# A change to a kernel

A Trainium2 kernel in raw Bass. Each change is traced through the code before it is run; then its result is given, and at the end why.

## The inputs

From the reference program:

~~~python
kernel_name = 'mk_seq_postln_d1_jaxref_r4_eec7fc'
_drawn_inputs = setup_inputs
def setup_inputs(seed: int=0):
    np.random.seed(seed)
    _w = jnp.asarray
    def _L0_attn_setup():
        import jax, jax.numpy as jnp
        import numpy as np
        B, T, C = (2, 512, 256)
        N_HEAD = 16
        HEAD_DIM = C // N_HEAD
        ATTN_MODE = 'local'
        LOCAL_ATTN_CTX = 64
        def build_mask(n, attn_mode, local_attn_ctx):
            i = jnp.arange(n)[:, None]
            j = jnp.arange(n)[None, :]
            causal = j <= i
            if attn_mode == 'all':
                return causal
            if attn_mode == 'local':
                return causal & (j >= i - local_attn_ctx)
            if attn_mode == 'strided':
                return causal & (j % local_attn_ctx == 0)
            raise ValueError(attn_mode)
        key = jax.random.key(seed)
        k1, k2, k3 = jax.random.split(key, 3)
        s = 0.02
        return {'x': jax.random.normal(k1, (B, T, C), dtype=jnp.float32), 'W_attn': jax.random.normal(k2, (C, 3 * C), dtype=jnp.float32) * s, 'b_attn': jnp.zeros((3 * C,), dtype=jnp.float32), 'W_proj': jax.random.normal(k3, (C, C), dtype=jnp.float32) * s, 'b_proj': jnp.zeros((C,), dtype=jnp.float32)}
    _L0_attn_in = _L0_attn_setup()
    def _L0_ffn_setup():
        import jax, jax.numpy as jnp
        import numpy as np
        LN_EPS = 1e-12
        key = jax.random.key(seed)
        ks = jax.random.split(key, 8)
        B, S, H, I, E = (4, 512, 256, 1024, 8)
        sH = 1.0 / np.sqrt(H)
        sI = 1.0 / np.sqrt(I)
        return {'hidden_states': jax.random.normal(ks[0], (B, S, H), dtype=jnp.float32), 'Wr': jax.random.uniform(ks[1], (E, H), jnp.float32, -sH, sH), 'W1': jax.random.uniform(ks[2], (E, H, I), jnp.float32, -sH, sH), 'b1': jax.random.uniform(ks[3], (E, I), jnp.float32, -sH, sH), 'Wo': jax.random.uniform(ks[4], (I, H), jnp.float32, -sI, sI), 'bo': jax.random.uniform(ks[5], (H,), jnp.float32, -sI, sI), 'gamma': jnp.ones((H,), jnp.float32), 'beta': jnp.zeros((H,), jnp.float32)}
    _L0_ffn_in = _L0_ffn_setup()
    _d = {'L0_attn_x': _L0_attn_in['x'], 'L0_attn_W_attn': _L0_attn_in['W_attn'], 'L0_attn_b_attn': _L0_attn_in['b_attn'], 'L0_attn_W_proj': _L0_attn_in['W_proj'], 'L0_attn_b_proj': _L0_attn_in['b_proj'], 'L0_ffn_Wr': _L0_ffn_in['Wr'], 'L0_ffn_W1': _L0_ffn_in['W1'], 'L0_ffn_b1': _L0_ffn_in['b1'], 'L0_ffn_Wo': _L0_ffn_in['Wo'], 'L0_ffn_bo': _L0_ffn_in['bo'], 'L0_ffn_gamma': _L0_ffn_in['gamma'], 'L0_ffn_beta': _L0_ffn_in['beta']}
    _x0 = _d['L0_attn_x']
    _d['L0_attn_x'] = jax.random.normal(jax.random.fold_in(jax.random.key(seed), 1), (2, 2048, 256), dtype=_x0.dtype)
    del _x0
    return _d
def setup_inputs(seed=0):
    import zlib
    import numpy as np
    out = dict(_drawn_inputs(seed))
    spreads = {'L0_attn_b_attn': (0.0, 0.1),
     'L0_attn_b_proj': (0.0, 0.1),
     'L0_ffn_gamma': (1.0, 0.2),
     'L0_ffn_beta': (0.0, 0.1)}
    factors = {'L0_attn_W_attn': 3.177, 'L0_ffn_b1': 8.0, 'L0_ffn_bo': 5.907}
    for name, (base, spread) in spreads.items():
        noise = np.random.default_rng([zlib.crc32(name.encode()), seed]).standard_normal(out[name].shape)
        drawn = base * np.exp(spread * noise) if base else spread * noise
        out[name] = jnp.asarray(drawn.astype(out[name].dtype))
    for name, factor in factors.items():
        out[name] = (out[name] * factor).astype(out[name].dtype)
    return out
~~~

## The kernel

This version passes the check below. Parts that the changes do not touch are left out, as marked.

~~~python
import concourse.bass as bass
from concourse import mybir
from contextlib import ExitStack
def attention_then_routed_ffn(
    nc: bass.Bass,
    x: bass.AP,
    w_attn: bass.AP,
    b_attn: bass.AP,
    w_proj: bass.AP,
    b_proj: bass.AP,
    w_router: bass.AP,
    w1: bass.AP,
    b1: bass.AP,
    w_out: bass.AP,
    b_out: bass.AP,
    gamma: bass.AP,
    beta: bass.AP,
    out: bass.AP,
):
    f32, f16, bf16 = mybir.dt.float32, mybir.dt.float16, mybir.dt.bfloat16
    i32 = mybir.dt.int32
    ALU = mybir.AluOpType
    ACT = mybir.ActivationFunctionType
    AX = mybir.AxisListType
    P = 128
    B, T, C = x.shape
    E, _, I = w1.shape
    N = B * T
    HEADS = 16
    HD = C // HEADS
    BLK = 64
    SCALE = float(HD) ** -0.5
    TILES = N // P
    SEQ = T // P
    CC = C // P
    PAIRS = HEADS // 2
    STRIPS = PAIRS // CC
    UNITS_T = CC * 2
    STACK = 3 * HD
    MROWS = STACK + BLK
    ALIGNED = 2 * STACK
    LEAD = 4
    VRING = 4
    VW = 3 * HD
    IC = I // P
    HALF = P // 2
    MIXED = E // 2
    SLOT_TILES = TILES + MIXED
    ENTRIES = TILES + 2 * MIXED
    SOURCES = 3 * E
    WHOLE = (N - E * (P - 1)) // P
    REGION = N + P
    SLOTS = E * REGION + E * P
    W_UP = 64.0
    W_DOWN = 1.0 / W_UP
    DEN = 1.0 / 256
    EPS_OUTER, EPS_FFN = 1e-5, 1e-12
    ONE, MASKED = 32768.0, -65504.0
    SHUT = -1e30
    ROW = C + 1
    NO_TOKEN = 1 << 20
    UNITS = E * CC
# ... lines 63 to 66 left out
    slots = nc.dram_tensor("slots", [SLOTS, ROW], f32, kind="Internal").ap()
    qk_s = nc.dram_tensor("qk_s", [2, TILES // 2, P, 3, CC, 2 * P], f16, kind="Internal").ap()
    PARTS = ((0, 0, 1), (0, 1, 0))
    def wait(eng, sem, count):
        if not isinstance(count, int) or count > 0:
            eng.wait_ge(sem, count)
    ctx = ExitStack()
    with ctx:
        def sb(name, shape, dt):
            return ctx.enter_context(nc.sbuf_tensor(name, shape, dt))
        def sem(name):
            return ctx.enter_context(nc.semaphore(name))
# ... lines 79 to 83 left out
        w1s = [sb(f"w1_{s}", [P, UNITS, I], f16) for s in ("hi", "lo")]
        w1_in = sb("w1_in", [P, I], f32)
# ... lines 86 to 101 left out
        shut = sb("shut", [1, P], bf16)
        sel = sb("sel", [P, 2 * UNITS_T, 32], f32)
        spread = sb("spread", [P, UNITS_T, P], f16)
        before = sb("before", [P, P], bf16)
        ones_b = sb("ones_b", [P, P], bf16)
# ... lines 107 to 117 left out
        probs = sb("probs", [P, UNITS_T, STRIPS, 2, BLK], f32)
# ... lines 119 to 134 left out
        x1T = sb("x1T", [P, CC, P], f32)
# ... lines 136 to 175 left out
        room_t = wa_in[0:1, :, :].rearrange("p k c -> p (k c)")
        def room_table(at, shape):
            a, b = shape
            return room_t[:, at:at + a * b].rearrange("p (a b) -> p a b", b=b)
# ... lines 180 to 202 left out
        rs_b = sb("rs_b", [P, 1], f32)
        ps = ctx.enter_context(nc.psum_tensor("ps", [P, 8, 512], f32))
        def ps_x(t):
            return ps[:, 0 if t >= LEAD else 4 + t % 2, 0:CC * P].rearrange("p (k t) -> p k t", k=CC)
        def ps_qk(t):
            return ps[:, 6 if t < LEAD and t % 2 else 0, :].rearrange("p (w m t) -> p w m t", w=2, m=CC)
        ps_x1 = ps[:, 1, 0:CC * P].rearrange("p (k t) -> p k t", k=CC)
        ps_proj = ps[:, 1, 0:C]
        ps_v = ps[:, 1, 0:C]
        ps_s = [ps[:, 2 + k, :] for k in range(2)]
        ps_t = [ps[:, 4 + k, :] for k in range(2)]
        ps_num = ps[:, 6, 0:UNITS_T * BLK].rearrange("p (u q) -> p u q", u=UNITS_T)
        ps_den = ps[:, 6, 448:448 + BLK]
        ps_rden = ps[:, 7, 0:UNITS_T * BLK].rearrange("p (u q) -> p u q", u=UNITS_T)
        ps_lg = ps[:, 7, 0:E]
        ps_rank = ps[:, 7, 0:2 * E]
        ps_mx = ps[0:P - ALIGNED, 2, 0:P].bitcast(bf16).rearrange("p (e m n) -> p e m n", e=2, m=CC)
        ps_h = [ps[:, 2 * k:2 * k + 2, :] for k in range(2)]
        ps_y = [ps[:, 4 + k, 0:C] for k in range(2)]
        ps_sx = [ps[:, 6 + k, 0:CC * P].rearrange("p (k t) -> p k t", k=CC) for k in range(2)]
        qk_w_ld, v_w_ld, attn_w_ld = sem("qk_w_ld"), sem("v_w_ld"), sem("attn_w_ld")
        small_ld, ffn_w_ld = sem("small_ld"), sem("ffn_w_ld")
# ... lines 225 to 231 left out
        w1_ld = [sem(f"w1_ld{k}") for k in range(2)]
# ... lines 233 to 243 left out
        s_done, mx_done, mxT_done, mxT_out = sem("s_done"), sem("mx_done"), sem("mxT_done"), sem("mxT_out")
        st_done, exp_done, pv_done = sem("st_done"), sem("exp_done"), sem("pv_done")
# ... lines 246 to 249 left out
        x1_done, number_done, x1T_done, x1T_out = sem("x1_done"), sem("number_done"), sem("x1T_done"), sem("x1T_out")
        lg_done, lg_out = sem("lg_done"), sem("lg_out")
        w1h_done, w1l_done = sem("w1h_done"), sem("w1l_done")
# ... lines 253 to 268 left out
        QK_LOADS, ATTN_LOADS, SMALL_LOADS, FFN_LOADS = 2, 3, 2, 4
        QK_STORES, ROW_STORES = 6, 3
        N_CONSTS = 1
        def apart(eng):
            eng.wait_ge(attn_w_ld, 16 * ATTN_LOADS)
        def a_tile(t):
            return 0 <= t < TILES
        def upto(t):
            return min(t + 1, TILES)
        FIRST, LAST = -LEAD, TILES + 3
        def unit(step):
            return step % CC, step // CC, 2 * (step % CC) + step // CC
        def stack_loads(g):
            return sum(4 + 2 * (n > 0) for n in range(g % 2, g + 1, 2))
        def turned(it):
            if it < 0:
                return range(min(it + LEAD + (it > FIRST), LEAD), min(it + LEAD + 2, LEAD))
            return range(it + LEAD, min(it + LEAD + 1, TILES))
        WO_AT, WO_PIECES = 8, 4
        def wo_piece(it):
            n = it - WO_AT
            return slice(n * IC // WO_PIECES, (n + 1) * IC // WO_PIECES) if 0 <= n < WO_PIECES else None
        def first_block(t, b):
            return b == 0 and t % SEQ == 0
        def walk_slots(body):
            last = SLOT_TILES - 1
            for j in range(-2, last + 3):
                body(j, j % 2, j + 2 <= last, 0 <= j + 1 <= last, 0 <= j <= last, 0 <= j - 1 <= last, 0 <= j - 2 <= last)
        def entries(t):
            return [t] if t < TILES else [2 * t - TILES, 2 * t - TILES + 1]
        def landed(t):
            return sum(len(entries(n)) for n in range(t % 2, t + 1, 2))
        block = ctx.enter_context(nc.Block())
        @block.sync
        def _(sp):
# ... lines 304 to 313 left out
            def constant_rows(k):
                sp.dma_start(qs[k][1:ALIGNED:2, :, :],
                             ident_w[0:STACK, :].unsqueeze(1).broadcast_to([STACK, HEADS, 2 * P])).then_inc(rows_st[k], 16)
                sp.dma_start(qs[k][ALIGNED:MROWS, :, :],
                             ident_w[STACK:BLK, :].unsqueeze(1).broadcast_to([BLK - STACK, HEADS, 2 * P]))\
                    .then_inc(rows_st[k], 16)
                sp.dma_start(ks[k][1:ALIGNED:2, :, :, :].rearrange("p b h n -> p (b h) n"),
                             mask_w[STACK:ALIGNED, :].unsqueeze(1).broadcast_to([ALIGNED - STACK, 2 * HEADS, 2 * P]))\
                    .then_inc(rows_st[k], 16)
# ... lines 323 to 325 left out
            def stack_sources(g):
                return (qk_s[w, g].rearrange("(h d) j m n -> (d j) h m n", d=HD) for w in range(2))
            def windows(g, m, new):
                k = g % 2
                dst = ks[k][0:ALIGNED:2, 0, :, :].rearrange("r (h m) n -> r h m n", m=CC)[:, :, m, :]
                sp.dma_start(dst[:, :, BLK:2 * P], new[:, :, m, 0:2 * P - BLK]).then_inc(stack_ld[k], 16)
                if g > 0:
                    prev = qk_s[1, g - 1].rearrange("(h d) j m n -> (d j) h m n", d=HD)
                    sp.dma_start(dst[:, :, 0:BLK], prev[:, :, m, 2 * P - BLK:2 * P]).then_inc(stack_ld[k], 16)
            def stacks_begin(g):
                k = g % 2
                sp.wait_ge(qk_st[k], 16 * QK_STORES * (g // 2 + 1))
                wait(sp, st_done, 4 * (2 * g - 2))
                q, new = stack_sources(g)
                sp.dma_start(qs[k][0:ALIGNED:2, :, :].rearrange("r (h m) n -> r h (m n)", m=CC),
                             q.rearrange("r h m n -> r h (m n)")).then_inc(stack_ld[k], 16)
                windows(g, 0, new)
            def stacks_end(g):
                k = g % 2
                q, new = stack_sources(g)
                windows(g, 1, new)
                sp.dma_start(ks[k][0:ALIGNED:2, 1, :, :].rearrange("r (h m) n -> r h (m n)", m=CC),
                             new.rearrange("r h m n -> r h (m n)")).then_inc(stack_ld[k], 16)
            for it in range(FIRST, LAST + 1):
# ... lines 350 to 360 left out
                if a_tile(n):
                    cols = slice(n % 2 * I // 2, (n % 2 + 1) * I // 2)
                    wait(sp, w1l_done, n - 1)
                    sp.dma_start(w1_in[:, cols], w1_units[n // 2][:, cols]).then_inc(w1_ld[n % 2], 16)
                n = it + LEAD + 2
                if a_tile(n) and n > 2:
# ... lines 367 to 387 left out
                if n % 2 == 1 and a_tile(n):
                    g = n // 2
                    for part in range(2):
                        sp.wait_ge(qkl_done if part else qkh_done, n + 1)
                        for w in range(2):
                            for term in range(3):
# ... lines 394 to 400 left out
            def rows_of(dst, t, first, last, landing):
                n = P // len(entries(t))
                for k, entry in enumerate(entries(t)):
                    at = sp.value_load(base[0:1, entry:entry + 1], min_val=0, max_val=SLOTS - n)
                    sp.dma_start(dst[k * n:(k + 1) * n, :], slots[bass.ds(at, n), first:last]).then_inc(landing, 16)
            rows_of(xa[0], 0, 0, C, xa_ld[0])
            rows_of(xa[1], 1, 0, C, xa_ld[1])
# ... lines 408 to 410 left out
            for j in range(SLOT_TILES):
# ... lines 412 to 426 left out
                if 0 <= e < E:
                    at = sp.value_load(pad_at[0:1, e:e + 1], min_val=0, max_val=SLOTS - P)
                    sp.dma_start(slots[bass.ds(at, P), :], fill[:, :]).then_inc(pad_st, 16)
            sp.wait_ge(out_st[0], 16 * ((SLOT_TILES + 1) // 2))
            sp.wait_ge(out_st[1], 16 * (SLOT_TILES // 2))
# ... lines 432 to 434 left out
            def link(ins):
                step[0] += 1
                ins.then_inc(consts_step, 1)
                pool.wait_ge(consts_step, step[0])
# ... lines 439 to 511 left out
            def count_up(out, pattern, base=0):
                return nc.gpsimd.iota(out, pattern=pattern, base=base, channel_multiplier=0,
                                      allow_small_or_imprecise_dtypes=True)
# ... lines 515 to 559 left out
            def body3(j, p, load, up, down, norm, emit):
                if emit:
                    apart(pool)
                    pool.wait_ge(fin_done, j - 1)
                    pool.wait_ge(number_out, j - 1)
                    nc.gpsimd.indirect_dma_start(
                        out=out_rows, out_offset=bass.IndirectOffsetOnAxis(ap=token_i[p][:, :], axis=0),
                        in_=fin[p], in_offset=None, bounds_check=N - 1, oob_is_err=False)\
                        .then_inc(out_st[p], 16)
                if norm:
                    pool.wait_ge(mva_done, j)
                    wait(pool, z_done, j - 1)
                    nc.gpsimd.tensor_tensor(ve_a[:, :], mv_a[:, 1:2], eps_ffn[:, :], ALU.add)\
                        .then_inc(vea_done, 1)
                    pool.wait_ge(vea_done, j)
                    nc.gpsimd.tensor_tensor(rs_a[:, :], ve_a[:, :], power[:, :], ALU.pow)\
                        .then_inc(rsa_done, 1)
                if down:
                    pool.wait_ge(xr_ld[p], 16 * landed(j))
                    wait(pool, y2_done, j - 1)
                    nc.gpsimd.tensor_tensor(xbo[p], xr[p], bo[:, :], ALU.add).then_inc(xbo_done, 1)
                    wait(pool, z_done, j - 1)
                    nc.gpsimd.tensor_tensor(xbe[p], xr[p], bet[:, :], ALU.add).then_inc(xbe_done, 1)
                if norm:
                    pool.wait_ge(mvb_done, j)
                    wait(pool, fin_done, j - 1)
                    nc.gpsimd.tensor_tensor(ve_b[:, :], mv_b[:, 1:2], eps_outer[:, :], ALU.add)\
                        .then_inc(veb_done, 1)
                    pool.wait_ge(veb_done, j)
                    nc.gpsimd.tensor_tensor(rs_b[:, :], ve_b[:, :], power[:, :], ALU.pow)\
                        .then_inc(rsb_done, 1)
            walk_slots(body3)
        @block.scalar
        def _(act):
            act.dma_start(wr_in[:, :], w_router).then_inc(small_ld, 16)
            act.dma_start(b1_in[:, :], b1.rearrange("e (k p) -> (e k) p", p=P)).then_inc(small_ld, 16)
            act.wait_ge(qk_w_ld, 16 * QK_LOADS)
            nc.scalar.activation(wa[0][:, :, 0:2 * C], wa_in[:, :, 0:2 * C], ACT.Copy, scale=W_UP).then_inc(whi_done, 1)
            act.wait_ge(bqk_clear, 1)
            nc.scalar.activation(bqk[0:1, :], bqk_in[:, :], ACT.Copy, scale=W_UP).then_inc(whi_done, 1)
            def window_rows(k, b):
                heads = ks[k][ALIGNED:P, b, :, :].rearrange("r (i e m) (t n) -> r i e m t n", e=2, m=CC, t=2)
                for e in range(2):
                    for t in range(2):
                        last = nc.scalar.activation(heads[:, :, e, :, t, :], last_rows[:, b, :, :, :], ACT.Copy)
                last.then_inc(window_done[k], 1)
            for it in range(FIRST, LAST + 1):
                def exps(step):
                    u = unit(step)[2]
                    if it == step == 0:
                        for k in range(2):
                            act.wait_ge(rows_st[k], 16 * ROW_STORES)
                    act.wait_ge(st_done, 4 * it + step + 1)
                    wait(act, pv_done, 4 * it + step - 3)
                    nc.scalar.activation(probs[:, u, :, :, :], ps_t[step % 2].rearrange("p (i e q) -> p i e q", i=STRIPS, e=2),
                                         ACT.Exp, scale=SCALE).then_inc(exp_done, 1)
                def maxima_rows(b):
                    q = qs[it // 2 % 2][ALIGNED:P, :, it % 2 * P + b * BLK:it % 2 * P + b * BLK + BLK]
                    nc.scalar.activation(q.rearrange("p (i h) n -> p i h n", i=STRIPS),
                                         ps_mx.rearrange("p e m n -> p (e m) n").unsqueeze(1)
                                         .broadcast_to([P - ALIGNED, STRIPS, 2 * CC, BLK]),
                                         ACT.Copy, scale=1.0 / ONE).then_inc(mxT_out, 1)
                new, old, routed = it + LEAD, it - 2, it - 3
                for t in turned(it):
                    act.wait_ge(xT_done, t + 1)
                    wait(act, v_done, t - 3)
                    nc.scalar.activation(xT[t % 4][0][:, :, :], ps_x(t), ACT.Copy).then_inc(xh_done, 1)
                if a_tile(routed):
                    act.wait_ge(lg_done, routed + 1)
                    wait(act, onehot_done, routed)
                    nc.scalar.activation(logits[:, :], ps_lg, ACT.Copy).then_inc(lg_out, 1)
                if it == FIRST + 1:
                    act.wait_ge(v_w_ld, 16)
                    nc.scalar.activation(wa[0][:, :, 2 * C:3 * C], wa_in[:, :, 2 * C:3 * C], ACT.Copy, scale=W_UP)\
                        .then_inc(whi_done, 1)
                if it == FIRST + 2:
                    act.wait_ge(setupT_done, 1)
                    nc.scalar.activation(wrT[:, :, :], ps[:, 1, 0:CC * E].rearrange("p (k e) -> p k e", k=CC), ACT.Copy)
                    nc.scalar.activation(b1T[:, :], ps[:, 1, P:P + E * IC], ACT.Copy).then_inc(setupT_out, 1)
                    act.wait_ge(attn_w_ld, 16 * ATTN_LOADS)
                    nc.scalar.activation(bv_up[:, :], bv[:, :], ACT.Copy, scale=W_UP).then_inc(bvup_done, 1)
                if it == FIRST + 3:
                    nc.scalar.activation(wp[0][:, :, :], wp_in, ACT.Copy, scale=W_UP).then_inc(whi_done, 1)
                if wo_piece(it):
                    act.wait_ge(ffn_w_ld, 16 * FFN_LOADS)
# ... lines 645 to 654 left out
                if a_tile(n):
                    act.wait_ge(rdenT_done, n + 1)
                    wait(act, att_done, n)
                    nc.scalar.activation(rdenT[:, :, :], ps_rden, ACT.Copy).then_inc(rdenT_out, 1)
                if cur:
                    exps(1)
                if a_tile(new):
                    act.wait_ge(qk_done, new + 1)
                    wait(act, qk_st[new // 2 % 2], 16 * QK_STORES * (new // 4))
                    nc.scalar.activation(qk[new // 2 % 2][0][:, :, :, new % 2 * P:new % 2 * P + P].rearrange("p w m t -> p (w m) t"),
                                         ps_qk(new).rearrange("p w m t -> p (w m) t"), ACT.Copy, scale=W_DOWN)\
                        .then_inc(qkh_done, 1)
                if it == FIRST + 1:
                    act.wait_ge(last_done, 1)
                    window_rows(0, 0)
                if it == FIRST + 2:
                    window_rows(0, 1)
                if it == FIRST + 3:
                    window_rows(1, 0)
                    window_rows(1, 1)
                if cur:
                    exps(2)
                    exps(3)
                    piece, cols = it // 2, slice(it % 2 * I // 2, (it % 2 + 1) * I // 2)
                    act.wait_ge(w1_ld[it % 2], 16 * (it // 2 + 1))
                    nc.scalar.activation(w1s[0][:, piece, cols], w1_in[:, cols], ACT.Copy, scale=W_UP)\
                        .then_inc(w1h_done, 1)
                if a_tile(old):
                    act.wait_ge(x1T_done, old + 1)
                    wait(act, lg_done, old)
                    nc.scalar.activation(x1T[:, :, :], ps_x1, ACT.Copy).then_inc(x1T_out, 1)
            def body3(j, p, load, up, down, norm, emit):
                if load:
                    act.wait_ge(sT_done, j + 3)
                    wait(act, h_done, 2 * j + 2)
                    nc.scalar.activation(sT[p][0][:, :, :], ps_sx[p], ACT.Copy).then_inc(sh_done, 1)
                if up:
                    if j + 1 == TILES:
                        act.wait_ge(slots_known, 2)
                    owners = [act.value_load(expert[0:1, n:n + 1], min_val=0, max_val=E - 1) for n in entries(j + 1)]
                    width = P // len(owners)
                    wait(act, hl_done, 2 * j)
                    for half in range(2):
                        act.wait_ge(h_done, 2 * j + 3 + half)
                        ics = range(half * IC // 2, (half + 1) * IC // 2)
                        for ic in ics:
                            col = (ic % (IC // 2)) * P
                            for n, e in enumerate(owners):
                                last = nc.scalar.activation(
                                    g[1 - p][:, ic, n * width:(n + 1) * width],
                                    ps_h[1 - p][:, half, col + n * width:col + (n + 1) * width], ACT.Gelu,
                                    bias=b1T[:, bass.ds(e * IC + ic, 1)], scale=W_DOWN)
                        last.then_inc(g_done, 1)
                        act.wait_ge(g_done, 2 * j + 3 + half)
                        wait(act, ffn_done, j)
                        nc.scalar.activation(h[1 - p][0][:, ics[0]:ics[-1] + 1, :],
                                             g[1 - p][:, ics[0]:ics[-1] + 1, :], ACT.Copy).then_inc(hh_done, 1)
            nc.scalar.activation(table_in[:, :], zero[0:1, :], ACT.Gelu)
            act.wait_ge(slots_known, 1)
            walk_slots(body3)
        @block.vector
        def _(dve):
            dve.wait_ge(ident_done, 1)
            nc.vector.tensor_reduce(less[:, :], ident[:, 1:P:4], AX.X, ALU.add).then_inc(less_step, 1)
            dve.wait_ge(less_step, 1)
            nc.vector.tensor_scalar(less[:, :], less[:, :], -1.0, None, ALU.mult).then_inc(less_step, 1)
            dve.wait_ge(less_step, 2)
# ... lines 722 to 726 left out
            dve.wait_ge(whi_done, 2)
            nc.vector.scalar_tensor_tensor(bqk[32:33, :], bqk_in[:, :], W_UP, bqk[0:1, :],
                                           ALU.mult, ALU.subtract).then_inc(wlo_done, 1)
            for it in range(FIRST, LAST + 1):
                def maxima(step):
                    if not a_tile(it):
                        return
                    u = unit(step)[2]
                    dve.wait_ge(s_done, 4 * it + step + 1)
                    wait(dve, mxT_done, it - 1)
                    at = MROWS - ALIGNED + STRIPS * u
                    nc.vector.tensor_reduce(mx[it % 2][:, at:at + STRIPS],
                                            ps_s[step % 2].rearrange("p (i k) -> p i k", k=P), AX.X, ALU.max)\
                        .then_inc(mx_done, 1)
                new, done, old, routed = it + LEAD, it - 1, it - 2, it - 3
                maxima(0)
                maxima(1)
                if a_tile(old):
                    dve.wait_ge(proj_done, old + 1)
                    dve.wait_ge(xrb_done, old + 1)
                    wait(dve, x1_done, old)
                    nc.vector.scalar_tensor_tensor(y[:, :], ps_proj, W_DOWN, xres[old % 2][:, :],
                                                   ALU.mult, ALU.add).then_inc(y_done, 1)
                    dve.wait_ge(y_done, old + 1)
                    nc.vector.bn_stats(stats[:, :], y[:, :]).then_inc(bn_done, 1)
                    apart(dve)
                    dve.wait_ge(bn_done, old + 1)
                    wait(dve, rstd_done, old)
                    nc.vector.bn_aggr(meanvar[:, :], stats[:, :]).then_inc(mv_done, 1)
                for t in turned(it):
# ... lines 757 to 784 left out
                if a_tile(old):
                    dve.wait_ge(rstd_done, old + 1)
                    wait(dve, x1T_done, old - 1)
                    wait(dve, disp_st[old % 2], 16 * (old // 2))
                    nc.vector.tensor_scalar(row[old % 2][:, 0:C], y[:, :], meanvar[:, 0:1], rstd[:, :],
                                            ALU.subtract, ALU.mult).then_inc(x1_done, 1)
                if a_tile(routed):
                    dve.wait_ge(lg_out, routed + 1)
                    nc.vector.tensor_reduce(top[:, :], logits[:, :], AX.X, ALU.max).then_inc(top_done, 1)
                    dve.wait_ge(top_done, routed + 1)
                    nc.vector.scalar_tensor_tensor(pick[:, :], logits[:, :], top[:, :], desc[:, :],
                                                   ALU.is_equal, ALU.mult).then_inc(pick_done, 1)
                    dve.wait_ge(pick_done, routed + 1)
                    nc.vector.tensor_reduce(first[:, :], pick[:, :], AX.X, ALU.max).then_inc(first_done, 1)
                    dve.wait_ge(first_done, routed + 1)
                    wait(dve, rank_done, routed)
                    nc.vector.tensor_scalar(onehot[:, :], desc[:, :], first[:, :], None, ALU.is_equal)\
                        .then_inc(onehot_done, 1)
                if a_tile(done):
                    piece, cols = done // 2, slice(done % 2 * I // 2, (done % 2 + 1) * I // 2)
                    dve.wait_ge(w1h_done, done + 1)
                    nc.vector.scalar_tensor_tensor(w1s[1][:, piece, cols], w1_in[:, cols], W_UP,
                                                   w1s[0][:, piece, cols], ALU.mult, ALU.subtract)\
# ... lines 808 to 820 left out
                if a_tile(routed):
# ... lines 822 to 830 left out
                    dve.wait_ge(placed_done, routed + 1)
                    nc.vector.tensor_reduce(slot_f[:, :], placed[:, :], AX.X, ALU.add).then_inc(slotf_done, 1)
                    apart(dve)
                    dve.wait_ge(slotf_done, routed + 1)
# ... lines 835 to 851 left out
            def link(ins):
                step[0] += 1
                ins.then_inc(table_step, 1)
                dve.wait_ge(table_step, step[0])
# ... lines 856 to 874 left out
            def place_runs(number, passed, skips, a, b):
                n = b - a
                link(nc.vector.tensor_tensor(passed, number.unsqueeze(2).broadcast_to([1, n, SOURCES]),
                                             upto_s[:, 1:SOURCES + 1].unsqueeze(1).broadcast_to([1, n, SOURCES]), ALU.is_ge))
                link(nc.vector.tensor_tensor(skips, passed, skip[:, :].unsqueeze(1).broadcast_to([1, n, SOURCES]), ALU.mult))
                link(nc.vector.tensor_reduce(offset[:, a:b], skips, AX.X, ALU.add))
                link(nc.vector.scalar_tensor_tensor(base_f[:, a:b], number, float(P), offset[:, a:b], ALU.mult, ALU.add))
            def name_experts(passed, a, b):
                link(nc.vector.tensor_reduce(expert_f[:, a:b], passed[:, :, 0:SOURCES - 1], AX.X, ALU.add))
                for n in (E, 2 * E):
                    link(nc.vector.scalar_tensor_tensor(expert_f[:, a:b], passed[:, :, n - 1], -float(E), expert_f[:, a:b],
                                                        ALU.mult, ALU.add))
                nc.vector.tensor_copy(expert[:, a:b], expert_f[:, a:b]).then_inc(slots_known, 1)
# ... lines 888 to 899 left out
            def body3(j, p, load, up, down, norm, emit):
                def split(t, buf, half):
                    a, b = half * IC // 2, (half + 1) * IC // 2
                    dve.wait_ge(hh_done, 2 * t + 1 + half)
                    wait(dve, ffn_done, t - 1)
                    nc.vector.tensor_tensor(h[buf][1][:, a:b, :], g[buf][:, a:b, :], h[buf][0][:, a:b, :],
                                            ALU.subtract).then_inc(hl_done, 1)
                if norm:
                    dve.wait_ge(ffn_done, j)
                    dve.wait_ge(xbo_done, j)
                    wait(dve, ng_done, j - 1)
                    nc.vector.scalar_tensor_tensor(y2, ps_y[1 - p], W_DOWN, xbo[1 - p],
                                                   ALU.mult, ALU.add).then_inc(y2_done, 1)
                if emit:
                    dve.wait_ge(rsb_done, j - 1)
                    wait(dve, out_st[p], 16 * ((j - 2) // 2))
                    nc.vector.tensor_scalar(fin[p], z, mv_b[:, 0:1], rs_b[:, :],
                                            ALU.subtract, ALU.mult).then_inc(fin_done, 1)
                if norm:
                    dve.wait_ge(y2_done, j)
                    nc.vector.bn_stats(stats_a[:, :], y2).then_inc(bna_done, 1)
                    apart(dve)
                    dve.wait_ge(bna_done, j)
                    wait(dve, rsa_done, j - 1)
                    nc.vector.bn_aggr(mv_a[:, :], stats_a[:, :]).then_inc(mva_done, 1)
                if down:
                    split(j, p, 1)
                if load:
                    dve.wait_ge(sh_done, j + 3)
                    wait(dve, h_done, 2 * j + 2)
                    nc.vector.tensor_tensor(sT[p][1][:, :, :], ps_sx[p], sT[p][0][:, :, :], ALU.subtract)\
                        .then_inc(sl_done, 1)
                if norm:
                    apart(dve)
                    dve.wait_ge(token_ld[1 - p], 16 * landed(j - 1))
                    wait(dve, out_st[1 - p], 16 * ((j - 1) // 2))
                    nc.vector.tensor_copy(token_i[1 - p][:, :], token[1 - p][:, 1:2]).then_inc(number_out, 1)
                    dve.wait_ge(mva_done, j)
                    wait(dve, z_done, j - 1)
                    nc.vector.scalar_tensor_tensor(ng, y2, mv_a[:, 0:1], gam[:, :],
                                                   ALU.subtract, ALU.mult).then_inc(ng_done, 1)
                    dve.wait_ge(rsa_done, j)
                    dve.wait_ge(ng_done, j)
                    dve.wait_ge(xbe_done, j)
                    wait(dve, fin_done, j - 1)
                    nc.vector.scalar_tensor_tensor(z, ng, rs_a[:, :], xbe[1 - p],
                                                   ALU.mult, ALU.add).then_inc(z_done, 1)
                    dve.wait_ge(z_done, j)
                    nc.vector.bn_stats(stats_b[:, :], z).then_inc(bnb_done, 1)
                    apart(dve)
                    dve.wait_ge(bnb_done, j)
                    wait(dve, rsb_done, j - 1)
                    nc.vector.bn_aggr(mv_b[:, :], stats_b[:, :]).then_inc(mvb_done, 1)
                if up:
                    split(j + 1, 1 - p, 0)
            walk_slots(body3)
        @block.tensor
        def _(pe):
            mm = nc.tensor.matmul
            def product(dst, left, right, start=True, stop=True):
                terms = [(l, r) for k in range(len(left)) for l, r in
                         ((left[k][0], right[k][0]), (left[k][1], right[k][0]), (left[k][0], right[k][1]))]
                for n, (l, r) in enumerate(terms):
                    last = mm(dst, l, r, start=start and n == 0, stop=stop and n == len(terms) - 1)
                return last
            def queries(t, c, i, e, b):
                return qs[t // 2 % 2][:, CC * (2 * i + e) + c, t % 2 * P + b * BLK:t % 2 * P + b * BLK + BLK]
            def keys(t, c, i, e, b):
                return ks[t // 2 % 2][:, b, CC * (2 * i + e) + c, t % 2 * P:t % 2 * P + P]
            pe.wait_ge(ident_done, 1)
            for it in range(FIRST, LAST + 1):
                def scores(step):
                    if not a_tile(it):
                        return
                    c, b, u = unit(step)
                    if step == 0:
                        pe.wait_ge(stack_ld[it // 2 % 2], 16 * stack_loads(it // 2))
                        wait(pe, mxT_out, 2 * it)
                    if it in (0, 2) and step == 0:
                        pe.wait_ge(rows_st[it // 2], 16 * ROW_STORES)
                        pe.wait_ge(window_done[it // 2], 2)
                    wait(pe, mx_done, 4 * it + step - 1)
                    first = first_block(it, b)
                    if first:
                        mm(ps_s[step % 2].rearrange("p (i k) -> p i k", i=STRIPS), ones_b[0:1, :],
                           shut[:, :].unsqueeze(1).broadcast_to([1, STRIPS, P]),
                           start=True, stop=False, skip_group_check=True)
                    for i in range(STRIPS):
                        for e in range(2):
                            last = mm(ps_s[step % 2][BLK * e:BLK * e + BLK, i * P:(i + 1) * P],
                                      queries(it, c, i, e, b)[0:MROWS], keys(it, c, i, e, b)[0:MROWS],
                                      start=i == 0 and not first, stop=i == STRIPS - 1,
                                      tile_position=(0, BLK * e), skip_group_check=True)
                    last.then_inc(s_done, 1)
                def scores_t(step):
                    if not a_tile(it):
                        return
                    c, b, u = unit(step)
                    pe.wait_ge(mxT_out, 2 * it + b + 1)
                    wait(pe, exp_done, 4 * it + step - 1)
                    first = first_block(it, b)
                    if first:
                        mm(ps_t[step % 2].rearrange("p (i q) -> p i q", i=STRIPS), shut[:, :],
                           ones_b[0:1, :].unsqueeze(1).broadcast_to([1, STRIPS, P]),
                           start=True, stop=False, skip_group_check=True)
                    for i in range(STRIPS):
                        for e in range(2):
                            at = i * P + e * BLK
                            last = mm(ps_t[step % 2][:, at:at + BLK], keys(it, c, i, e, b), queries(it, c, i, e, b),
                                      start=i + e == 0 and not first, stop=i + e == STRIPS, skip_group_check=True)
                    last.then_inc(st_done, 1)
                done, old, routed, new = it - 1, it - 2, it - 3, it + LEAD
                def values(step):
                    if not a_tile(done):
                        return
                    c, b, u = unit(step)
                    pe.wait_ge(exp_done, 4 * done + step + 1)
                    if step == 0:
                        pe.wait_ge(vtop_ld[done % 2], 16 * (done // 2 + 1))
                        if done > 0:
                            pe.wait_ge(vlow_ld[done % 2], 16 * ((done + 1) // 2))
                        wait(pe, att_done, done)
                    v = (v_odd if b else v_even)[done % VRING]
                    for e in range(2):
                        for i in range(STRIPS):
                            mm(ps_num[32 * i:32 * i + 32, u, :], v[:, STRIPS * c + i, HD * e:HD * e + 2 * HD],
                               probs[:, u, i, e, :], start=step + e == 0, stop=e == 1,
                               tile_position=(0, 32 * i), skip_group_check=True)
                        for i in range(STRIPS):
                            last = mm(ps_den[32 * i:32 * i + 32, :], sel[:, 2 * u + e, :], probs[:, u, i, e, :],
                                      start=False, stop=step == UNITS_T - 1 and e == 1,
                                      tile_position=(0, 32 * i), skip_group_check=True)
                    last.then_inc(pv_done, 1)
                scores(0)
                scores(1)
                values(0)
                values(1)
                if a_tile(old):
                    pe.wait_ge(al_done, old + 1)
                    wait(pe, x1T_out, old)
                    wait(pe, v_out, upto(it))
                    if old == 0:
                        pe.wait_ge(wlo_done, 3)
                    product(ps_proj, [tuple(attT[s][:, 2 * c:2 * c + 2, :].rearrange("p b q -> p (b q)") for s in range(2))
                                      for c in range(CC)],
                            [(wp[0][:, c, :], wp[1][:, c, :]) for c in range(CC)]).then_inc(proj_done, 1)
                for t in turned(it):
                    pe.wait_ge(xin_ld[t % 3], 16 * (t // 3 + 1))
                    if t >= LEAD:
                        pe.wait_ge(qkh_done, t)
                        pe.wait_ge(qkl_done, t)
                    else:
                        wait(pe, xl_done, t - 1)
                    for k in range(CC):
                        last = nc.tensor.transpose(ps_x(t)[:, k, :], xin[t % 3][:, k * P:(k + 1) * P], ident[:, :])
                    last.then_inc(xT_done, 1)
                if a_tile(routed):
                    pe.wait_ge(x1T_out, routed + 1)
                    wait(pe, rdenT_out, upto(it - 2))
                    wait(pe, next_done, routed)
                    for k in range(CC):
                        last = mm(ps_lg, x1T[:, k, :], wrT[:, k, :], start=k == 0, stop=k == CC - 1)
                    last.then_inc(lg_done, 1)
                scores(2)
                scores(3)
                values(2)
                values(3)
                if a_tile(it + 1):
                    m = it + 1
                    if m == 0:
                        pe.wait_ge(consts_done, N_CONSTS)
                        pe.wait_ge(setupT_out, 1)
                        pe.wait_ge(wlo_done, 2)
                    wait(pe, y_done, old + 1)
                    product(ps_v, [(xT[m % 4][0][:, k, :], xT[m % 4][1][:, k, :]) for k in range(CC)],
                            [(wa[0][:, k, 2 * C:3 * C], wa[1][:, k, 2 * C:3 * C]) for k in range(CC)]).then_inc(v_done, 1)
                if a_tile(it):
                    pe.wait_ge(mx_done, 4 * it + 4)
                    for m in range(CC):
                        last = nc.tensor.transpose(ps_mx[:, :, m, :], mx[it % 2][:, :], ident_b[:, :])
                    last.then_inc(mxT_done, 1)
                def queries_keys(ms):
                    if not a_tile(new):
                        return
                    if ms[0] == 0:
                        pe.wait_ge(xl_done, new + 1)
# ... lines 1086 to 1120 left out
                if a_tile(old):
                    pe.wait_ge(x1_done, old + 1)
                    pe.wait_ge(v_out, upto(it + 1))
                    for k in range(CC):
                        last = nc.tensor.transpose(ps_x1[:, k, :], row[old % 2][:, k * P:(k + 1) * P], ident[:, :])
                    last.then_inc(x1T_done, 1)
                scores_t(2)
                scores_t(3)
                if a_tile(routed):
                    pe.wait_ge(onehot_done, routed + 1)
                    wait(pe, rdenT_out, upto(done))
                    mm(ps_rank[:, 0:E], before[:, :], onehot[:, :], start=True, stop=True)
                    mm(ps_rank[:, E:2 * E], ones_b[:, :], onehot[:, :], start=True, stop=True).then_inc(rank_done, 1)
            TURNS, AHEAD = 17, 3
            def body3(j, p, load, up, down, norm, emit):
                if load:
                    pe.wait_ge(xa_ld[p], 16 * landed(j + 2))
                    wait(pe, sl_done, j + 1)
                    for k in range(CC):
                        last = nc.tensor.transpose(ps_sx[p][:, k, :], xa[p][:, k * P:(k + 1) * P], ident[:, :])
                    last.then_inc(sT_done, 1)
                if up:
                    if j + 1 == TILES:
                        pe.wait_ge(slots_known, 2)
                    owners = [pe.value_load(expert[0:1, n:n + 1], min_val=0, max_val=E - 1) for n in entries(j + 1)]
                    width = P // len(owners)
                    pe.wait_ge(sl_done, j + 2)
                def weights(s, e, k, ic):
                    return w1s[s][:, bass.ds(e * CC + k, 1), ic * P:(ic + 1) * P].rearrange("p a i -> p (a i)")
                if down:
                    wait(pe, y2_done, j - 1)
                def output(first, last):
                    for n in range(first, last):
                        ic, (hs, ws) = n // 3, ((0, 0), (1, 0), (0, 1))[n % 3]
                        if n in (0, 3 * IC // 2):
                            pe.wait_ge(hl_done, 2 * j + 1 + (n > 0))
                        ins = mm(ps_y[p], h[p][hs][:, ic, :], wo[ws][:, ic, :], start=n == 0, stop=n == 3 * IC - 1)
                        if n == 3 * IC - 1:
                            ins.then_inc(ffn_done, 1)
                def turns(g):
                    return max(g - AHEAD, 0) * TURNS // (IC * CC - AHEAD)
                for ic in range(IC):
                    half, col = ic // (IC // 2), (ic % (IC // 2)) * P
                    if up and col == 0:
                        wait(pe, g_done, 2 * j - 1 + half)
                    for part in range(CC):
                        if up:
                            m, ks_in = (part, range(CC)) if len(owners) > 1 else (0, (part,))
                            at = slice(m * width, (m + 1) * width)
                            for k in ks_in:
                                for n, (ws, ss) in enumerate(((0, 0), (1, 0), (0, 1))):
                                    up_ins = mm(ps_h[1 - p][:, half, col + m * width:col + (m + 1) * width],
                                                weights(ws, owners[m], k, ic), sT[1 - p][ss][:, k, at],
                                                start=k + n == 0, stop=k == CC - 1 and n == 2)
                            if col == (IC // 2 - 1) * P and part == CC - 1:
                                up_ins.then_inc(h_done, 1)
                        if down:
                            g0 = ic * CC + part
                            output(turns(g0), turns(g0 + 1))
                if down:
                    output(TURNS, 3 * IC)
# ... lines 1182 to 1185 left out
_INS = ['L0_attn_x', 'L0_attn_W_attn', 'L0_attn_b_attn', 'L0_attn_W_proj', 'L0_attn_b_proj', 'L0_ffn_Wr',
        'L0_ffn_W1', 'L0_ffn_b1', 'L0_ffn_Wo', 'L0_ffn_bo', 'L0_ffn_gamma', 'L0_ffn_beta']
_OUTS = [((2, 2048, 256), 'float32')]
def kernel(**inputs):
# ... lines 1190 to 1195 left out
    for name in _INS:
        a = _np.ascontiguousarray(inputs[name])
        arrays[f"in_{name}_dram"] = a
        args.append(nc.dram_tensor(f"in_{name}_dram", a.shape, _mybir.dt.from_np(a.dtype), kind="ExternalInput").ap())
    for i, (shape, dtype) in enumerate(_OUTS):
        dt = _mybir.dt.from_np(_np.dtype(dtype))
        args.append(nc.dram_tensor(f"out_{i}_dram", shape, dt, kind="ExternalOutput").ap())
# ... lines 1203 to 1207 left out
~~~

## The check

Each version is built for the chip and then run in the instruction-level simulator with its race detector on. The run must end, and the outputs must be finite and agree with the reference within bounds. A version can fail by a data race, a semaphore race, a deadlock, NaN or inf, wrong values, a read of memory that it has not written, or a refusal by the build. The simulator fills memory that was never written with NaN and refuses most reads of bytes that still belong to an earlier tile.

## Change 1, to the kernel above

~~~diff
--- before.py
+++ after.py
@@ -209,8 +209,8 @@
         ps_x1 = ps[:, 1, 0:CC * P].rearrange("p (k t) -> p k t", k=CC)
         ps_proj = ps[:, 1, 0:C]
         ps_v = ps[:, 1, 0:C]
-        ps_s = [ps[:, 2 + k, :] for k in range(2)]
-        ps_t = [ps[:, 4 + k, :] for k in range(2)]
+        ps_s = [ps[:, k, :] for k in (2, 5, 2, 3)]
+        ps_t = [ps[:, k, :] for k in (4, 5, 3, 4)]
         ps_num = ps[:, 6, 0:UNITS_T * BLK].rearrange("p (u q) -> p u q", u=UNITS_T)
         ps_den = ps[:, 6, 448:448 + BLK]
         ps_rden = ps[:, 7, 0:UNITS_T * BLK].rearrange("p (u q) -> p u q", u=UNITS_T)
@@ -611,7 +611,7 @@
                             act.wait_ge(rows_st[k], 16 * ROW_STORES)
                     act.wait_ge(st_done, 4 * it + step + 1)
                     wait(act, pv_done, 4 * it + step - 3)
-                    nc.scalar.activation(probs[:, u, :, :, :], ps_t[step % 2].rearrange("p (i e q) -> p i e q", i=STRIPS, e=2),
+                    nc.scalar.activation(probs[:, u, :, :, :], ps_t[step].rearrange("p (i e q) -> p i e q", i=STRIPS, e=2),
                                          ACT.Exp, scale=SCALE).then_inc(exp_done, 1)
                 def maxima_rows(b):
                     q = qs[it // 2 % 2][ALIGNED:P, :, it % 2 * P + b * BLK:it % 2 * P + b * BLK + BLK]
@@ -672,13 +672,6 @@
                 if it == FIRST + 3:
                     window_rows(1, 0)
                     window_rows(1, 1)
-                if cur:
-                    exps(2)
-                    exps(3)
-                    piece, cols = it // 2, slice(it % 2 * I // 2, (it % 2 + 1) * I // 2)
-                    act.wait_ge(w1_ld[it % 2], 16 * (it // 2 + 1))
-                    nc.scalar.activation(w1s[0][:, piece, cols], w1_in[:, cols], ACT.Copy, scale=W_UP)\
-                        .then_inc(w1h_done, 1)
                 if a_tile(old):
                     act.wait_ge(x1T_done, old + 1)
                     wait(act, lg_done, old)
@@ -709,6 +702,13 @@
                         wait(act, ffn_done, j)
                         nc.scalar.activation(h[1 - p][0][:, ics[0]:ics[-1] + 1, :],
                                              g[1 - p][:, ics[0]:ics[-1] + 1, :], ACT.Copy).then_inc(hh_done, 1)
+                if cur:
+                    exps(2)
+                    exps(3)
+                    piece, cols = it // 2, slice(it % 2 * I // 2, (it % 2 + 1) * I // 2)
+                    act.wait_ge(w1_ld[it % 2], 16 * (it // 2 + 1))
+                    nc.scalar.activation(w1s[0][:, piece, cols], w1_in[:, cols], ACT.Copy, scale=W_UP)\
+                        .then_inc(w1h_done, 1)
             nc.scalar.activation(table_in[:, :], zero[0:1, :], ACT.Gelu)
             act.wait_ge(slots_known, 1)
             walk_slots(body3)
@@ -736,7 +736,7 @@
                     wait(dve, mxT_done, it - 1)
                     at = MROWS - ALIGNED + STRIPS * u
                     nc.vector.tensor_reduce(mx[it % 2][:, at:at + STRIPS],
-                                            ps_s[step % 2].rearrange("p (i k) -> p i k", k=P), AX.X, ALU.max)\
+                                            ps_s[step].rearrange("p (i k) -> p i k", k=P), AX.X, ALU.max)\
                         .then_inc(mx_done, 1)
                 new, done, old, routed = it + LEAD, it - 1, it - 2, it - 3
                 maxima(0)
@@ -978,15 +978,18 @@
                     if it in (0, 2) and step == 0:
                         pe.wait_ge(rows_st[it // 2], 16 * ROW_STORES)
                         pe.wait_ge(window_done[it // 2], 2)
-                    wait(pe, mx_done, 4 * it + step - 1)
+                    if step in (1, 3):
+                        wait(pe, exp_done, 4 * (it - 1) + (2 if step == 1 else 3))
+                    if step == 2:
+                        pe.wait_ge(mx_done, 4 * it + 1)
                     first = first_block(it, b)
                     if first:
-                        mm(ps_s[step % 2].rearrange("p (i k) -> p i k", i=STRIPS), ones_b[0:1, :],
+                        mm(ps_s[step].rearrange("p (i k) -> p i k", i=STRIPS), ones_b[0:1, :],
                            shut[:, :].unsqueeze(1).broadcast_to([1, STRIPS, P]),
                            start=True, stop=False, skip_group_check=True)
                     for i in range(STRIPS):
                         for e in range(2):
-                            last = mm(ps_s[step % 2][BLK * e:BLK * e + BLK, i * P:(i + 1) * P],
+                            last = mm(ps_s[step][BLK * e:BLK * e + BLK, i * P:(i + 1) * P],
                                       queries(it, c, i, e, b)[0:MROWS], keys(it, c, i, e, b)[0:MROWS],
                                       start=i == 0 and not first, stop=i == STRIPS - 1,
                                       tile_position=(0, BLK * e), skip_group_check=True)
@@ -996,16 +999,17 @@
                         return
                     c, b, u = unit(step)
                     pe.wait_ge(mxT_out, 2 * it + b + 1)
-                    wait(pe, exp_done, 4 * it + step - 1)
+                    if step in (0, 3):
+                        wait(pe, exp_done, 4 * it + step // 3)
                     first = first_block(it, b)
                     if first:
-                        mm(ps_t[step % 2].rearrange("p (i q) -> p i q", i=STRIPS), shut[:, :],
+                        mm(ps_t[step].rearrange("p (i q) -> p i q", i=STRIPS), shut[:, :],
                            ones_b[0:1, :].unsqueeze(1).broadcast_to([1, STRIPS, P]),
                            start=True, stop=False, skip_group_check=True)
                     for i in range(STRIPS):
                         for e in range(2):
                             at = i * P + e * BLK
-                            last = mm(ps_t[step % 2][:, at:at + BLK], keys(it, c, i, e, b), queries(it, c, i, e, b),
+                            last = mm(ps_t[step][:, at:at + BLK], keys(it, c, i, e, b), queries(it, c, i, e, b),
                                       start=i + e == 0 and not first, stop=i + e == STRIPS, skip_group_check=True)
                     last.then_inc(st_done, 1)
                 done, old, routed, new = it - 1, it - 2, it - 3, it + LEAD
@@ -1033,7 +1037,6 @@
                 scores(0)
                 scores(1)
                 values(0)
-                values(1)
                 if a_tile(old):
                     pe.wait_ge(al_done, old + 1)
                     wait(pe, x1T_out, old)
@@ -1043,6 +1046,7 @@
                     product(ps_proj, [tuple(attT[s][:, 2 * c:2 * c + 2, :].rearrange("p b q -> p (b q)") for s in range(2))
                                       for c in range(CC)],
                             [(wp[0][:, c, :], wp[1][:, c, :]) for c in range(CC)]).then_inc(proj_done, 1)
+                values(1)
                 for t in turned(it):
                     pe.wait_ge(xin_ld[t % 3], 16 * (t // 3 + 1))
                     if t >= LEAD:
@@ -1063,7 +1067,6 @@
                 scores(2)
                 scores(3)
                 values(2)
-                values(3)
                 if a_tile(it + 1):
                     m = it + 1
                     if m == 0:
@@ -1073,6 +1076,7 @@
                     wait(pe, y_done, old + 1)
                     product(ps_v, [(xT[m % 4][0][:, k, :], xT[m % 4][1][:, k, :]) for k in range(CC)],
                             [(wa[0][:, k, 2 * C:3 * C], wa[1][:, k, 2 * C:3 * C]) for k in range(CC)]).then_inc(v_done, 1)
+                values(3)
                 if a_tile(it):
                     pe.wait_ge(mx_done, 4 * it + 4)
                     for m in range(CC):
~~~

### Trace

**Step 1. The hunks in order.**
- `ps_s` becomes four entries, banks 2, 5, 2, 3. `ps_t` becomes banks 4, 5, 3, 4. Formerly these were 2, 3 and 4, 5 by `step % 2`.
- Scalar `exps` reads `ps_t[step]`.
- The block `if cur: exps(2); exps(3); ...w1h_done` leaves the scalar `for it` loop. It touches `exp_done`, `w1_ld`, `w1s[0]`, `w1h_done`.
- The same block reappears after the `for half` loop of the scalar `body3`, at the indentation of `if up:`.
- Vector `maxima` reads `ps_s[step]`.
- `scores` loses the wait `mx_done >= 4*it+step-1`. Steps 1 and 3 now wait on `exp_done`, step 2 on `mx_done >= 4*it+1`. Its matmuls write `ps_s[step]`.
- `scores_t` waits on `exp_done` only at steps 0 and 3, and writes `ps_t[step]`.
- `values(1)` moves behind the `ps_proj` product, and `values(3)` behind the `ps_v` product.

**Step 2. Bank 2.** Users in one tile are scores(0), scores(2), then the `ps_mx` transposes.
- scores(0) of tile `it` follows `wait(pe, mxT_out, 2 * it)`, so both `maxima_rows` reads of the previous tile have finished.
- scores(2) waits for `mx_done >= 4*it+1`, the completion of maxima(0). At it=0 that is 1, at it=5 it is 21.
- The transposes wait for `mx_done >= 4*it+4`, so maxima(2) has finished.

Bank 2 is ordered.

**Step 3. Bank 3.** scores(3) and scores_t(2) share it. scores_t(2) follows, on the PE queue, the wait `mx_done >= 4*it+4`, which covers maxima(3). The next tile's scores(3) waits for `exp_done >= 4*(it-1)+3`, meaning exps(2) of the previous tile. At it=0 that count is -1 and the helper skips it, and no exps has read the bank yet. The order is sound, provided exps(2) really is the third increment of its tile.

**Step 4. Bank 4.** scores_t(0) waits for `exp_done >= 4*it`, all four exps of the previous tile. scores_t(3) waits for `4*it + 3//3 = 4*it+1`, which is exps(0) of the same tile. `ps_x(t)` for t<4 also uses banks 4 and 5. `turned` gives t=0,1 at it=-4, t=2 at -3, t=3 at -2 and nothing at -1. At it=-1, `pe.wait_ge(xl_done, new + 1)` asks for 4. The vector lines that increment `xl_done` are left out, so the exact reads it covers are not shown. By its name and use it closes tile 3's reads before it=0.

**Step 5. Bank 5.** scores(1) writes it, maxima(1) reads it, scores_t(1) overwrites it after `mx_done >= 4*it+4`, and exps(1) reads it. scores(1) of the next tile waits for `exp_done >= 4*(it-1)+2`, which is exps(1). At it=0 the count is -2 and is skipped; the `xl_done` wait of step 4 stands in front. The operands remain full 512-column fp32 banks in legal PSUM, with one bank per matmul.

**Step 6. The moved values.** The order values(0), 1, 2, 3 is kept, so `start=step + e == 0` still comes first in bank 6 and `pv_done` counts the same steps. Between them go products into bank 1 only. Does the projection wait need values(1)? It waits for `al_done >= old+1`, a result of tile it-2, whose values ran at iteration it-1. No cycle arises there.

**Step 7. Where does the scalar block run now?** The scalar `body3` has its `def` at twelve spaces and its body at sixteen; `if cur:` is at sixteen, hence inside `body3`. `walk_slots(body3)` is called only after the whole `for it in range(FIRST, LAST + 1)` loop, and after `act.wait_ge(slots_known, 1)`. `cur` and `exps` are closure names. The assignment of `cur` is among the left-out lines, but what matters next is only that the attention loop no longer contains exps(2) or exps(3).

Who else increments `exp_done` inside that loop? The printed `exps` is the incrementing line. The remaining printed call is exps(1); exps(0) is presumably in the left-out stretch. The most the loop can give is two per tile, unless unseen lines duplicate the removed calls, which would have broken the previous counts.

**Step 8. Trip it=0 by hand.** PE: scores(0..3) pass their vector waits. scores_t(0) waits for `exp_done >= 0` and is skipped. scores_t(1) and scores_t(2) have no `exp_done` wait. scores_t(3) waits for `exp_done >= 1`, met by exps(0). `st_done` reaches 4. ACT: exps(0) sees `st_done >= 1`, exps(1) sees `st_done >= 2`, and `exp_done` is 2. exps(2) and exps(3) are not issued.

**Step 9. Trip it=1.** PE: scores(0) runs; scores(1) waits for `exp_done >= 2`, which holds. values(0) and values(1) of tile 0 wait for 1 and 2, and hold. scores(2) waits for `mx_done >= 5`, fine. scores(3) waits for `exp_done >= 4*0+3 = 3`. The count is 2. ACT can supply the third only through exps(0) of it=1, which first does `act.wait_ge(st_done, 5)`. The fifth `st_done` comes from scores_t(0) of it=1, later on the PE instruction stream than scores(3). PE waits for ACT and ACT waits for PE. The same shortage would stop values(2), which needs `exp_done >= 3`.

**Step 10. Second break.** Vector at it=1 has done=0 and runs `dve.wait_ge(w1h_done, 1)`. The only printed increment of `w1h_done` is in the moved block, reachable at best behind `slots_known`. The vector engine makes `slots_known` after its own `for it` loop. So this wait cannot be met: a break of its own, independent of the banks.

**Step 11. Weighing.** The new bank map appears ordered up to the point of the stall, with no conflict in it=0 or in the early part of it=1. At it=1 no schedule gets past these waits: PE at `exp_done >= 3`, ACT at `st_done >= 5`, and DVE at `w1h_done >= 1`. Values, NaN and phase three are never reached. The forecast is a deadlock, met in the second attention tile.

Verdict before the run: it deadlocks (chance of passing: 2 in 100).

### Result

The version deadlocked.

~~~text
DeadlockException: Deadlock detected!
simulate(): machine quiescent with 54 timeline(s) still parked — deadlock:
  core 0 I-118: parked on SemWait { wait: SyncWait { sync_type: semaphore, id: 145, ant_name: Some("qkh_done"), wait_mode: sem_ge_imm, wait_value: Some(6), wait_reg: None }, receive_overhead_ns: 0 }
  core 0 I-12173: parked on SemWait { wait: SyncWait { sync_type: semaphore, id: 154, ant_name: Some("exp_done"), wait_mode: sem_ge_imm, wait_value: Some(3), wait_reg: None }, receive_overhead_ns: 29 }
  core 0 I-2786: parked on SemWait { wait: SyncWait { sync_type: semaphore, id: 161, ant_name: Some("att_done"), wait_mode: sem_ge_imm, wait_value: Some(1), wait_reg: None }, receive_overhead_ns: 35 }
~~~

## Trying a fix

Steps 7 to 10 found it: I-12173, `exp_done` at 3, is `scores(3)` of it=1. `qkh_done` at 6 is likely starved behind `exps(0)`; `att_done` at 1 cannot be placed, and 51 entries are unprinted. The attention loop must regain exps(2), exps(3) and the `w1h_done` copy.

~~~diff
--- before.py
+++ after.py
@@ -677,4 +677,11 @@
                     wait(act, lg_done, old)
                     nc.scalar.activation(x1T[:, :, :], ps_x1, ACT.Copy).then_inc(x1T_out, 1)
+                if cur:
+                    exps(2)
+                    exps(3)
+                    piece, cols = it // 2, slice(it % 2 * I // 2, (it % 2 + 1) * I // 2)
+                    act.wait_ge(w1_ld[it % 2], 16 * (it // 2 + 1))
+                    nc.scalar.activation(w1s[0][:, piece, cols], w1_in[:, cols], ACT.Copy, scale=W_UP)\
+                        .then_inc(w1h_done, 1)
             def body3(j, p, load, up, down, norm, emit):
                 if load:
@@ -703,11 +710,4 @@
                         nc.scalar.activation(h[1 - p][0][:, ics[0]:ics[-1] + 1, :],
                                              g[1 - p][:, ics[0]:ics[-1] + 1, :], ACT.Copy).then_inc(hh_done, 1)
-                if cur:
-                    exps(2)
-                    exps(3)
-                    piece, cols = it // 2, slice(it % 2 * I // 2, (it % 2 + 1) * I // 2)
-                    act.wait_ge(w1_ld[it % 2], 16 * (it // 2 + 1))
-                    nc.scalar.activation(w1s[0][:, piece, cols], w1_in[:, cols], ACT.Copy, scale=W_UP)\
-                        .then_inc(w1h_done, 1)
             nc.scalar.activation(table_in[:, :], zero[0:1, :], ACT.Gelu)
             act.wait_ge(slots_known, 1)
~~~

Each tile again supplies four `exp_done` increments and one `w1h_done` before the next tile needs them. The block now follows the `x1T` copy. That adds no cycle: the PE already transposes into `ps_x1` before `scores_t(2)`, which `exps(2)` awaits, and `lg_done` comes earlier still. The bank order of steps 2 to 5 then holds. The remaining risk is a left-out line that relies on the old scalar order or on the old place of values(1) or values(3). Chance of passing: 88 in 100.

The patched version passed the check.

The pass confirms that the attention loop can run with the new bank map and the moved `values(1)` and `values(3)`; the patched version was not run on a chip. It does not show who owns the `qkh_done` and `att_done` waits. The patch cures the fault. It gives up only the move into `body3`; `exps(2)` now follows the `x1T` copy in ACT order. That "Each tile again supplies four" increments rests on the left-out call of `exps(0)`.

## Why change 1 failed

The rule comes from the code: a semaphore wait can end only if enough increments can be reached without passing that wait. Before the change, `exps(2)`, `exps(3)` and the copy that increments `w1h_done` stood in the scalar loop over `it`, so each tile supplied its own counts before the next tile asked for them. The waits are part of the program, so a chip would hang too.

The trace in hindsight. The forecast of a deadlock was right. Steps 7 to 9 decided it, and their numbers recount correctly. Step 7 rested on left-out lines for `exps(0)` and for the assignment of `cur`, and step 9 on the left-out call of `scores_t(0)`. ACT's wait for `st_done >= 5` is not among the printed parked waits either. Step 4 leaned on unseen increments of `xl_done`. Step 6 names only the products that the move puts between the values calls; between `values(1)` and `values(2)` also stand the transposes into bank 0, the logits in bank 7 and the score matmuls, none of which writes bank 6. The stop claimed in step 11, "DVE at `w1h_done >= 1`", is not among the printed parked waits, and left-out vector lines stand before it, so where the vector engine parked stays open; that `w1h_done >= 1` cannot be met follows from the code. The pass of the patched version also supports the bank map of steps 2 to 5, in the simulator only.

To carry over. When a block with semaphore increments moves between loops or into a nested function, find where that function is called and count the increments available at the first wait that needs them, tile by tile.
